# A change to a kernel

A Trainium2 kernel in raw Bass. Each change is traced through the code before it is run; then its result is given, and at the end why.

## The inputs

From the reference program:

~~~python
kernel_name = 'mk_flamingo_gated_d1_seqx_r4_7540d6'
~~~

The reference program's inputs, by name, type and shape:

~~~text
x: float32 [64, 128, 512]
ctx_512: float32 [64, 128, 128]
g_xattn: float32 [1]
g_ffn: float32 [1]
L0_ffn_Wr: float32 [512, 32]
L0_ffn_Wg: float32 [32, 512, 352]
L0_ffn_Wu: float32 [32, 512, 352]
L0_ffn_Wd: float32 [32, 352, 512]
L0_ffn_Wsg: float32 [512, 1408]
L0_ffn_Wsu: float32 [512, 1408]
L0_ffn_Wsd: float32 [1408, 512]
L0_ffn_Wse: float32 [512, 1]
~~~

## The kernel

This version passes the check below. Parts that the changes do not touch are left out, as marked.

~~~python
import concourse.bass as bass
from concourse import mybir
from contextlib import ExitStack
F32 = mybir.dt.float32
F32R = mybir.dt.float32r
U32 = mybir.dt.uint32
I32 = mybir.dt.int32
ALU = mybir.AluOpType
ACT = mybir.ActivationFunctionType
AX = mybir.AxisListType
NB, S, E = 64, 128, 512
NH, NKV, D = 32, 8, 16
G = NH // NKV
KC = E // 128
TOK = NB * S
NE, TOPK, CAP = 32, 4, 64
FE, FS = 352, 1408
FC = FS // 128
EPS = 1e-5
NC = 4
ROW = E + 2 * TOPK
TILE = 512
NT = TOK // TILE
TB = TILE // S
NPAIR = NE // 2
FEC = [(0, 128), (128, 128), (256, FE - 256)]
WCH = FS // (NB // 2)
def wait(eng, sem, value):
    if not isinstance(value, int) or value > 0:
        eng.wait_ge(sem, value)
def alone(eng, sem):
    eng.sem_inc(sem, 1)
class Count:
    def __init__(self, sem):
        self.sem, self.at, self.base, self.turn = sem, 0, 0, 0
    def inc(self, ins, n=1):
        self.at += n
        ins.then_inc(self.sem, n)
    def value(self):
        return self.base + self.at + self.turn
    def wait(self, eng):
        eng.wait_ge(self.sem, self.value())
# ... lines 43 to 50 left out
    def n(self):
        return 2 * self.pair + self.off
# ... lines 53 to 61 left out
def build(nc, x, ctx_in, g_xattn, g_ffn, Wr, Wg, Wu, Wd, Wsg, Wsu, Wsd, Wse, out):
    x_t = x
    out_rows = out.rearrange("b s e -> (b s) e")
    xn_dram = nc.dram_tensor("xn_rows", (TOK + 1, ROW), F32, kind="Internal").ap()
    xT_dram = nc.dram_tensor("xn_cols", (KC, 128, TOK), F32, kind="Internal").ap()
    stack = ExitStack()
    with stack:
        def maker(scope):
            def sb(name, shape, dt=F32):
                return scope.enter_context(nc.sbuf_tensor(name, shape, dt))
            def ps(name, shape, dt=F32):
                return scope.enter_context(nc.psum_tensor(name, shape, dt))
            def sem(name):
                return scope.enter_context(nc.semaphore(name))
            return sb, ps, sem
        sb, _, sem = maker(stack)
        ident = sb("ident", [128, 128])
# ... lines 79 to 86 left out
        WORK = TOK // 4
# ... lines 88 to 92 left out
        with ExitStack() as scope:
# ... lines 94 to 101 left out
            qt = [sb(f"qt{i}", [128, NC, G * 128], F32R) for i in range(2)]
            kt = [sb(f"kt{i}", [128, NC, 2 * 128], F32R) for i in range(2)]
            probs = [sb(f"probs{i}", [128, 2 * 512]) for i in range(4)]
            ot_sb = [sb(f"ot_sb{i}", [128, 512]) for i in range(2)]
            o_sb = sb("o_sb", [128, E])
            rec = sb("rec", [128, 16])
            x2 = [sb(f"x2_{i}", [128, E]) for i in range(2)]
# ... lines 109 to 113 left out
            st1, st2 = sb("st1", [128, 6]), sb("st2", [128, 6])
            mv1 = [sb(f"mv1_{i}", [128, 2]) for i in range(2)]
            mv2 = [sb(f"mv2_{i}", [128, 2]) for i in range(2)]
            ve1, rs1 = sb("ve1", [128, 1]), sb("rs1", [128, 1])
            ve2, rs2 = sb("ve2", [128, 1]), sb("rs2", [128, 1])
            mhalf = sb("mhalf", [128, 1])
            lg = [sb(f"lg{i}", [128, NE + 1]) for i in range(2)]
            v8 = [sb(f"v8_{i}", [128, 8]) for i in range(2)]
            i8 = sb("i8", [128, 8], U32)
            iota_e = sb("iota_e", [128, NE])
            idx_f = [sb(f"idx_f{i}", [128, TOPK]) for i in range(2)]
            is_top = [sb(f"is_top{i}", [128, TOPK, NE]) for i in range(2)]
            two_sum = sb("two_sum", [128, 2, NE])
            one_sum = sb("one_sum", [128, NE])
            gx, gf = sb("gx", [128, 1]), sb("gf", [128, 1])
            key_of = sb("key_of", [128, NB])
# ... lines 130 to 134 left out
            p_pv = ps("p_pv", [128, 512])
            p_ot = ps("p_ot", [128, 512])
# ... lines 137 to 146 left out
            spare_d, spare_p, spare_s = sem("spare_d"), sem("spare_p"), sem("spare_s")
# ... lines 148 to 150 left out
            rs1_done, rs2_done, qraw_done = sem("rs1_done"), sem("rs2_done"), sem("qraw_done")
            top_done, kept = sem("top_done"), sem("kept")
            stat1, stat2 = sem("stat1"), sem("stat2")
            ks_done, qs_done, xn_done = sem("ks_done"), sem("qs_done"), sem("xn_done")
            pool_chain, dve_chain = sem("pool_chain"), sem("dve_chain")
            tq_mm, k_mm, p1_mm, p2_mm = sem("tq_mm"), sem("k_mm"), sem("p1_mm"), sem("p2_mm")
            pv_mm, ot_mm, mt_mm = sem("pv_mm"), sem("ot_mm"), sem("mt_mm")
            xnT_mm, lg_mm = sem("xnT_mm"), sem("lg_mm")
            max_done, exp_done, tq_done = sem("max_done"), sem("exp_done"), sem("tq_done")
            kt_done, pv_done, mt_done = sem("kt_done"), sem("pv_done"), sem("mt_done")
            ot_done, x2_done, xnT_done, lg_done = sem("ot_done"), sem("x2_done"), sem("xnT_done"), sem("lg_done")
            FIRST, LAST = 7, 61
            def iterations(eng, body, count=None):
                for b in range(FIRST):
                    body(Batch((b - 1) // 2, b - 2 * ((b - 1) // 2)))
                start = count.at if count else 0
                with eng.Fori((FIRST - 1) // 2, (LAST - 1) // 2) as pair:
                    if count:
                        count.turn = (pair - (FIRST - 1) // 2) * count.per_turn
                    body(Batch(pair, 1))
                    body(Batch(pair, 2))
                if count:
                    assert count.at - start == count.per_turn, count.at - start
                    count.turn = 0
                    count.at = start + count.per_turn * ((LAST - FIRST) // 2)
                for b in range(LAST, NB + 4):
                    body(Batch((b - 1) // 2, b - 2 * ((b - 1) // 2)))
            def weights_load(B):
                return B.off == 1 and (not isinstance(B.pair, int) or 0 <= B.pair < NB // 2)
            def weights_split(B):
                return B.off == 2 and (not isinstance(B.pair, int) or 0 <= B.pair < NB // 2)
            def w_cols(tensor, pair):
                return tensor[:, :, :, :].rearrange("p w k n -> p (w k) n")[:, :, bass.ts(pair, WCH)]
            block = scope.enter_context(nc.Block())
            @block.sync
            def _(sp):
# ... lines 187 to 196 left out
                def body(B):
                    if isinstance(B.n, int) and B.n == 0:
                        load_in(B)
                        load_in(B + 1)
                        load_in(B + 2)
                    for c in range(NC):
                        b, h = (B - 1, 1) if c == 0 else (B, 0)
                        if c % 2 == 0 and b.ok:
                            wait(sp, mt_done, 2 * b.n + h + 1)
                            sp.dma_start(qt[b.par][0:65:64, 2 * h:2 * h + 2, :].bitcast(F32),
                                         mt[h][:, :].bitcast(F32)).then_inc(mrow_in[h], 16)
                        if c == 0:
                            if (B - 1).ok:
                                wait(sp, x2_done, (B - 1).n - 1)
                                sp.dma_start(xres[(B - 1).par][:, :], x_t[(B - 1).n]).then_inc(xres_in[(B - 1).par], 16)
                            if (B - 3).ok:
                                b = B - 3
                                wait(sp, xn_done, b.n + 1)
                                sp.dma_start(xn_dram[bass.ts(b.n, 128), 0:E], xn[b.par][:, :]).then_inc(xn_out[b.par], 16)
                        if c == 1:
                            if B.ok:
                                wait(sp, pv_mm, 2 * (B.n - 1))
                                if isinstance(B.n, int) and B.n < 2:
                                    sp.wait_ge(pads, 4)
                                sp.dma_start(vals[B.par][:, :, 0:D], ctx_in[B.n].rearrange("t (g d) -> t g d", d=D)).then_inc(v_in[B.par], 16)
                            if (B - 3).ok:
                                b = B - 3
                                wait(sp, xnT_done, b.n + 1)
                                alone(sp, spare_s)
                                sp.dma_start(xT_dram[:, :, bass.ts(b.n, 128)].rearrange("k p t -> p k t"), xnT[b.par][:, :, :]).then_inc(xnT_out[b.par], 16)
                        if c == 2 and (B + 3).ok:
                            load_in(B + 3)
                        if c == 2 and (B - 2).ok:
                            b = B - 2
                            wait(sp, x2_done, b.n + 1)
                            sp.dma_start(out_rows[bass.ts(b.n, 128), :], x2[b.par][:, :]).then_inc(x2_out[b.par], 16)
                    if weights_load(B):
                        wait(sp, wlo_done, B.pair)
                        alone(sp, spare_s)
                        for w, src in enumerate((Wsg, Wsu)):
                            sp.dma_start(wst[:, w, :, :], src.rearrange("(k p) n -> p k n", p=128)[:, :, bass.ts(B.pair, WCH)]).then_inc(wst_in, 16)
                    if isinstance(B.n, int) and B.n == LAST:
                        for i in range(2):
                            sp.wait_ge(xnT_out[i], 32)
                        sp.dma_start(x_first[:, :, :], xT_dram[:, :, 0:TILE].rearrange("k p t -> p k t")).then_inc(x_first_in, 16)
# ... lines 242 to 247 left out
            def _(pool):
# ... lines 249 to 254 left out
                nc.gpsimd.iota(iota_e[:, :], pattern=[[1, NE]], base=0, channel_multiplier=0,
                               allow_small_or_imprecise_dtypes=True).then_inc(id0, 1)
                pool.wait_ge(id0, 3)
                nc.gpsimd.iota(key_of[:, :], pattern=[[-S, NB]], base=TOK, channel_multiplier=-1,
                               allow_small_or_imprecise_dtypes=True).then_inc(id0, 1)
                pool.wait_ge(id0, 4)
                pool.wait_ge(pads, 8)
                chain = Count(pool_chain)
                def inverse_root(b, stat, mv, ve, rs, used, done):
                    pool.wait_ge(stat, b.n + 1)
                    alone(pool, spare_p)
                    chain.inc(nc.gpsimd.tensor_scalar(ve[:, :], mv[b.par][:, 1:2], EPS, None, ALU.add))
                    chain.wait(pool)
                    wait(pool, used, b.n)
                    alone(pool, spare_p)
                    nc.gpsimd.tensor_tensor(rs[:, :], ve[:, :], mhalf[:, :], ALU.pow).then_inc(done, 1)
                def k_stacks(b):
                    pool.wait_ge(kv_in[b.par], 16 * (b.half + 1))
                    wait(pool, k_mm, b.n)
                    alone(pool, spare_p)
                    kin = kv[b.par][:, :].rearrange("p (g d) -> p g d", d=D)
                    nc.gpsimd.tensor_scalar(ks[:, :, 16:32].bitcast(F32R), kin, 1.0, 0.0, ALU.mult, ALU.add)
                    chain.inc(nc.gpsimd.tensor_scalar(ks[:, :, 48:64].bitcast(F32R), kin, 1.0, 0.0, ALU.mult, ALU.add))
                    chain.wait(pool)
                    nc.gpsimd.tensor_tensor(ks[:, :, 32:48], kin, ks[:, :, 16:32], ALU.subtract).then_inc(ks_done, 1)
                def q_stacks(b):
                    pool.wait_ge(qraw_done, b.n + 1)
                    wait(pool, tq_mm, 4 * (b.n - 1))
                    alone(pool, spare_p)
                    def stack(part, g2):
                        return qs[b.par][:, :, :, g2, 16 * part:16 * part + 16]
                    def heads(g2):
                        return qraw[b.par][:, :].rearrange("p (c g i d) -> p c g i d", g=2, i=G, d=D)[:, :, g2, :, :]
                    for part in (1, 2):
                        for g2 in range(2):
                            last = nc.gpsimd.tensor_scalar(stack(part, g2).bitcast(F32R), heads(g2), 1.0, 0.0, ALU.mult, ALU.add)
                    chain.inc(last)
                    chain.wait(pool)
                    for g2 in range(2):
                        last = nc.gpsimd.tensor_tensor(stack(3, g2), heads(g2), stack(1, g2), ALU.subtract)
                    last.then_inc(qs_done, 1)
                def take_top(b):
                    pool.wait_ge(top_done, b.n + 1)
                    alone(pool, spare_p)
                    nc.gpsimd.tensor_copy(top_val[:, bass.ts(b.n, TOPK)], v8[b.par][:, 0:TOPK])
                    nc.gpsimd.tensor_copy(gate_z[:, bass.ts(b.n, 1)], lg[b.par][:, NE:NE + 1])
                    nc.gpsimd.tensor_copy(top_idx[:, bass.ts(b.n, TOPK)], idx_f[b.par][:, :])
                    nc.gpsimd.tensor_tensor(two_sum[:, :, :], is_top[b.par][:, 0:2, :], is_top[b.par][:, 2:4, :], ALU.add).then_inc(kept, 1)
                    pool.wait_ge(kept, b.n + 1)
                    alone(pool, spare_p)
                    chain.inc(nc.gpsimd.tensor_tensor(one_sum[:, :], two_sum[:, 0, :], two_sum[:, 1, :], ALU.add))
                    chain.wait(pool)
                    alone(pool, spare_p)
                    nc.gpsimd.tensor_tensor(chosen[:, bass.ts(b.n, 1), :].rearrange("p a e -> p (a e)"), one_sum[:, :],
                                            key_of[:, bass.ts(b.n, 1)].to_broadcast([128, NE]), ALU.mult)
                def body(B):
                    if isinstance(B.n, int) and B.n == 0:
                        inverse_root(B, stat1, mv1, ve1, rs1, qraw_done, rs1_done)
                        k_stacks(B)
                        q_stacks(B)
                        inverse_root(B + 1, stat1, mv1, ve1, rs1, qraw_done, rs1_done)
                    if (B + 1).ok:
                        k_stacks(B + 1)
                        q_stacks(B + 1)
                    if (B - 5).ok:
                        take_top(B - 5)
                    if (B + 2).ok:
                        inverse_root(B + 2, stat1, mv1, ve1, rs1, qraw_done, rs1_done)
                    if (B - 2).ok:
                        inverse_root(B - 2, stat2, mv2, ve2, rs2, xn_done, rs2_done)
                    if weights_split(B):
                        pool.wait_ge(whi_done, B.pair + 1)
                        alone(pool, spare_p)
                        nc.gpsimd.tensor_tensor(w_cols(wgu_l, B.pair), wst_cols, w_cols(wgu_h, B.pair).bitcast(F32), ALU.subtract).then_inc(wlo_done, 1)
                chain.per_turn = 2 * (1 + 1 + 1 + 1 + 1)
                iterations(pool, body, chain)
                take_top(Batch((NB - 2) // 2, 1))
            @block.scalar
            def _(act):
                act.wait_ge(g_in, 32)
                nc.scalar.activation(tanh_x[:, :], gx[:, :], ACT.Tanh).then_inc(tanh_done, 1)
                nc.scalar.activation(tanh_f[:, :], gf[:, :], ACT.Tanh).then_inc(tanh_done, 1)
                act.wait_ge(pads, 8)
                def k_evac(b):
                    act.wait_ge(k_mm, b.n + 1)
                    wait(act, p2_mm, 4 * (b.n - 1))
                    nc.scalar.activation(kt[b.par][0:64, :, 0:128], p_pv[0:64, :].rearrange("p (c t) -> p c t", c=NC), ACT.Copy)
                    nc.scalar.activation(kt[b.par][64:128, :, 128:256], p_pv[64:128, :].rearrange("p (c t) -> p c t", c=NC),
                                         ACT.Copy).then_inc(kt_done, 1)
                def q_evac(b, c):
                    act.wait_ge(tq_mm, 4 * b.n + c + 1)
                    wait(act, p2_mm, 4 * (b.n - 2) + c + 1)
                    nc.scalar.activation(qt[b.par][:, c, :], p_tq[:, :], ACT.Copy).then_inc(tq_done, 1)
                def pv_evac(b, s):
                    act.wait_ge(pv_mm, 2 * b.n + s + 1)
                    wait(act, ot_mm, 2 * (b.n - 1) + s + 1)
                    nc.scalar.activation(ot_sb[s][:, :], p_pv[:, :], ACT.Copy).then_inc(pv_done, 1)
                def body(B):
                    if isinstance(B.n, int) and B.n == 0:
                        k_evac(B)
                        q_evac(B, 0)
                    for c in range(NC):
                        b = B - 1
                        if b.ok:
                            act.wait_ge(p2_mm, 4 * b.n + c + 1)
                            wait(act, pv_mm, 2 * (b.n - 1) + c // 2 + 1)
                            nc.scalar.activation(probs[c][:, :], p_exp[:, :, :].rearrange("p a b -> p (a b)"), ACT.Exp,
                                                 scale=float(D) ** -0.5).then_inc(exp_done, 1)
                        b, h = (B - 1, 1) if c == 0 else (B, 0)
                        if c % 2 == 0 and b.ok:
                            act.wait_ge(mt_mm, 2 * b.n + h + 1)
                            wait(act, mrow_in[h], 16 * b.n)
                            nc.scalar.activation(mt[h][:, :], p_mt[:, :], ACT.Copy).then_inc(mt_done, 1)
                        if c == 1 and (B - 3).ok:
                            b = B - 3
                            act.wait_ge(xnT_mm, b.n + 1)
                            wait(act, xnT_out[b.par], 16 * b.half)
                            wait(act, lg_mm, b.n - 1)
                            nc.scalar.activation(xnT[b.par][:, :, :].rearrange("p k t -> p (k t)"), p_pv[:, :], ACT.Copy).then_inc(xnT_done, 1)
                        if c == 0 and (B - 2).ok:
                            pv_evac(B - 2, 1)
                        if c == 2 and (B - 1).ok:
                            pv_evac(B - 1, 0)
                        if c == 3 and (B + 1).ok:
                            k_evac(B + 1)
                        if c < 3 and B.ok:
                            q_evac(B, c + 1)
                        if c == 3 and (B + 1).ok:
                            q_evac(B + 1, 0)
                    if weights_split(B):
                        act.wait_ge(wst_in, 32 * (B.pair + 1))
                        nc.scalar.activation(w_cols(wgu_h, B.pair), wst_cols, ACT.Copy).then_inc(whi_done, 1)
                iterations(act, body)
            @block.vector
            def _(dve):
                for i in range(2):
                    nc.vector.memset(vals[i][:, :, 16:32], 0.0).then_inc(pads, 1)
                dve.wait_ge(pads, 2)
                for i in range(2):
# ... lines 394 to 405 left out
                def stats(source, st):
                    chain.inc(nc.vector.bn_stats(st[:, :], source))
                    return chain.value()
                def aggregate(b, st, count, mv, done):
                    dve.wait_ge(dve_chain, count)
                    alone(dve, spare_d)
                    nc.vector.bn_aggr(mv[b.par][:, :], st[:, :]).then_inc(done, 1)
                def stats_x(b):
                    dve.wait_ge(x_in[b.par], 16 * (b.half + 1))
                    return stats(xs[b.par][:, :], st1)
                def layer_norm(b, source, mv, rs, ready, target, done):
                    dve.wait_ge(ready, b.n + 1)
                    nc.vector.tensor_scalar(target[b.par][:, :], source[b.par][:, :], mv[b.par][:, 0:1], rs[:, 0:1],
                                            ALU.subtract, ALU.mult).then_inc(done, 1)
                def norm_x(b):
                    wait(dve, qs_done, b.n - 1)
                    layer_norm(b, xs, mv1, rs1, rs1_done, qraw, qraw_done)
                def p_out():
                    return p_ot[:, :].rearrange("p (i q r) -> p i q r", i=G, q=4)
                def invert_sums(b, s):
                    dve.wait_ge(ot_mm, 2 * b.n + s + 1)
                    chain.inc(nc.vector.reciprocal(rec[:, :].rearrange("p (i q) -> p i q", i=G), p_out()[:, :, :, D]))
                    return chain.value()
                def normalise(b, s, count):
                    dve.wait_ge(dve_chain, count)
                    if s == 0:
                        wait(dve, x2_done, b.n)
                    ov = o_sb[:, 256 * s:256 * s + 256].rearrange("p (q i d) -> p i q d", q=4, i=G)
                    rv = rec[:, :].rearrange("p (i q) -> p i q", i=G).unsqueeze(3).to_broadcast([128, G, 4, D])
                    nc.vector.tensor_tensor(ov, p_out()[:, :, :, 0:D], rv, ALU.mult).then_inc(ot_done, 1)
                def body(B):
                    if isinstance(B.n, int) and B.n == 0:
                        aggregate(B, st1, stats_x(B), mv1, stat1)
                        norm_x(B)
                        aggregate(B + 1, st1, stats_x(B + 1), mv1, stat1)
                    for c in range(NC):
                        if c == 2 and (B - 2).ok:
                            b = B - 2
                            dve.wait_ge(ot_done, 2 * b.n + 2)
                            dve.wait_ge(xres_in[b.par], 16 * (b.half + 1))
                            wait(dve, x2_out[b.par], 16 * b.half)
                            nc.vector.scalar_tensor_tensor(x2[b.par][:, :], o_sb[:, :], tanh_x[:, 0:1], xres[b.par][:, :],
                                                           ALU.mult, ALU.add).then_inc(x2_done, 1)
                        if c == 2 and (B - 4).ok:
                            b = B - 4
                            dve.wait_ge(lg_mm, b.n + 1)
                            wait(dve, kept, b.n - 1)
                            nc.vector.tensor_copy(lg[b.par][:, :], p_ot[:, 0:NE + 1]).then_inc(lg_done, 1)
                        if c == 1:
                            if (B - 2).ok:
                                inverted = invert_sums(B - 2, 1)
                            if (B + 2).ok:
                                aggregate(B + 2, st1, x_stats, mv1, stat1)
                            if (B - 2).ok:
                                normalise(B - 2, 1, inverted)
                        if c == 2 and (B - 2).ok:
                            dve.wait_ge(x2_done, (B - 2).n + 1)
                            x2_stats = stats(x2[B.par][:, :], st2)
                        if B.ok:
                            dve.wait_ge(p1_mm, 4 * B.n + c + 1)
                            if c % 2 == 0:
                                wait(dve, mt_mm, 2 * (B.n - 1) + c // 2 + 1)
                            nc.vector.tensor_reduce(negmax[c // 2][:, :].rearrange("p (g c i) -> p c i g", g=2, c=2)[:, c % 2, :, :],
                                                    p_max[:, :, :].rearrange("p a (h g t) -> p (a h) g t", g=2, t=128),
                                                    AX.X, ALU.max, negate=True).then_inc(max_done, 1)
                        if c == 0:
                            if (B + 1).ok:
                                norm_x(B + 1)
                            if (B + 2).ok:
                                x_stats = stats_x(B + 2)
                        if c == 2 and (B - 4).ok:
                            dve.wait_ge(lg_done, (B - 4).n + 1)
                            alone(dve, spare_d)
                            chain.inc(nc.vector.max(v8[B.par][:, :], lg[B.par][:, 0:NE]))
                            top_count = chain.value()
                        if c == 2 and (B - 2).ok:
                            aggregate(B - 2, st2, x2_stats, mv2, stat2)
                        if c == 2 and (B - 4).ok:
                            dve.wait_ge(dve_chain, top_count)
                            alone(dve, spare_d)
                            chain.inc(nc.vector.max_index(i8[:, :], v8[B.par][:, :], lg[B.par][:, 0:NE]))
                            top_count = chain.value()
                        if c == 3 and (B - 4).ok:
                            dve.wait_ge(dve_chain, top_count)
                            alone(dve, spare_d)
                            chain.inc(nc.vector.tensor_copy(idx_f[B.par][:, :], i8[:, 0:TOPK]))
                            top_count = chain.value()
                        if c == 3 and (B - 1).ok:
                            normalise(B - 1, 0, invert_sums(B - 1, 0))
                        if c == 3 and (B - 2).ok:
                            b = B - 2
                            wait(dve, xnT_mm, b.n - 1)
                            wait(dve, xn_out[b.par], 16 * b.half)
                            layer_norm(b, x2, mv2, rs2, rs2_done, xn, xn_done)
                        if c == 3 and (B - 4).ok:
                            dve.wait_ge(dve_chain, top_count)
                            alone(dve, spare_d)
                            nc.vector.tensor_tensor(is_top[B.par][:, :, :], iota_e[:, :].unsqueeze(1).to_broadcast([128, TOPK, NE]),
                                                    idx_f[B.par][:, :].unsqueeze(2).to_broadcast([128, TOPK, NE]), ALU.is_equal).then_inc(top_done, 1)
                chain.per_turn = 2 * (1 + 1 + 1 + 1 + 1 + 2)
                iterations(dve, body, chain)
            @block.tensor
            def _(pe):
                pe.wait_ge(consts, 1)
                pe.wait_ge(wr_in, 32)
                pe.wait_ge(pads, 8)
                mm, tr = nc.tensor.matmul, nc.tensor.transpose
                def k_cols(b):
                    pe.wait_ge(ks_done, b.n + 1)
                    wait(pe, pv_done, 2 * b.n - 3)
                    for c in range(NC):
                        last = tr(p_pv[:, 128 * c:128 * c + 128], ks[:, 2 * c:2 * c + 2, :].rearrange("p g r -> p (g r)"), ident[:, :])
                    last.then_inc(k_mm, 1)
# ... lines 519 to 524 left out
                def pv(b, s):
                    pe.wait_ge(exp_done, 4 * b.n + 2 * s + 2)
                    if s == 0:
                        pe.wait_ge(v_in[b.par], 16 * (b.half + 1))
                    wait(pe, pv_done, 2 * b.n + s)
                    if s == 1 and (b + 2).ok:
                        pe.wait_ge(kt_done, b.n + 3)
                    if s == 0 and (b - 2).ok:
                        pe.wait_ge(xnT_done, b.n - 1)
                    for q in range(4):
                        g = 4 * s + q
                        last = mm(p_pv[32 * q:32 * q + 32, :], vals[b.par][:, g, :],
                                  probs[2 * s + q // 2][:, 512 * (q % 2):512 * (q % 2) + 512], start=True, stop=True)
                    last.then_inc(pv_mm, 1)
                def o_cols(b, s):
                    pe.wait_ge(pv_done, 2 * b.n + s + 1)
                    wait(pe, ot_done, 2 * b.n + s)
                    if s == 0 and (b - 3).ok:
                        pe.wait_ge(lg_done, b.n - 2)
                    for i in range(G):
                        last = tr(p_ot[:, 128 * i:128 * i + 128], ot_sb[s][:, 128 * i:128 * i + 128], ident[:, :])
                    last.then_inc(ot_mm, 1)
                def body(B):
                    if isinstance(B.n, int) and B.n == 0:
                        k_cols(B)
                        q_cols(B, 0)
                    for c in range(NC):
# ... lines 552 to 560 left out
                        if c == 1 and (B - 3).ok:
                            b = B - 3
                            pe.wait_ge(xn_done, b.n + 1)
                            pe.wait_ge(pv_done, 2 * b.n + (4 if (b + 1).ok else 2))
                            wait(pe, xnT_done, b.n)
                            for k in range(KC):
                                last = tr(p_pv[:, 128 * k:128 * k + 128], xn[b.par][:, 128 * k:128 * k + 128], ident[:, :])
                            last.then_inc(xnT_mm, 1)
                        if c == 3 and (B + 1).ok:
                            k_cols(B + 1)
                        if c == 2 and (B - 1).ok:
                            pv(B - 1, 0)
                        if c == 2 and (B - 4).ok:
                            b = B - 4
                            pe.wait_ge(xnT_done, b.n + 1)
                            pe.wait_ge(ot_done, 2 * b.n + 6 if (b + 2).ok else 2 * NB)
                            wait(pe, lg_done, b.n)
                            for k in range(KC):
                                last = mm(p_ot[:, 0:NE + 1], xnT[b.par][:, k, :], wr[:, k, :], start=(k == 0), stop=(k == KC - 1))
                            last.then_inc(lg_mm, 1)
                        if c == 0 and (B - 2).ok:
                            pv(B - 2, 1)
                        if c == 1 and (B - 2).ok:
                            o_cols(B - 2, 1)
                        if c == 3 and (B - 1).ok:
                            o_cols(B - 1, 0)
                        b, h = (B - 1, 1) if c == 0 else (B, 0)
                        if c % 2 == 0 and b.ok:
                            pe.wait_ge(max_done, 4 * b.n + 2 * h + 2)
                            wait(pe, mt_done, 2 * b.n + h)
                            last = tr(p_mt[:, :], negmax[h][:, :], ident[:, :])
                            last.then_inc(mt_mm, 1)
                        if c < 3 and B.ok:
                            q_cols(B, c + 1)
# ... lines 595 to 605 left out
        with ExitStack() as scope:
# ... lines 607 to 654 left out
            ND = len(down_pieces)
# ... lines 656 to 678 left out
            LOOP = (2, NT - 2)
# ... lines 680 to 1029 left out
def hr(pair, f):
    return pair[f % 2]
_INS = ['x', 'ctx_512', 'g_xattn', 'g_ffn', 'L0_ffn_Wr', 'L0_ffn_Wg', 'L0_ffn_Wu', 'L0_ffn_Wd', 'L0_ffn_Wsg', 'L0_ffn_Wsu',
        'L0_ffn_Wsd', 'L0_ffn_Wse']
_OUTS = [((NB, S, E), 'float32')]
def kernel(**inputs):
# ... lines 1036 to 1041 left out
    for name in _INS:
        a = _np.ascontiguousarray(inputs[name])
        arrays[f"in_{name}_dram"] = a
        args.append(nc.dram_tensor(f"in_{name}_dram", a.shape, _mybir.dt.from_np(a.dtype), kind="ExternalInput").ap())
    for i, (shape, dtype) in enumerate(_OUTS):
        dt = _mybir.dt.from_np(_np.dtype(dtype))
        args.append(nc.dram_tensor(f"out_{i}_dram", shape, dt, kind="ExternalOutput").ap())
# ... lines 1049 to 1053 left out
~~~

## The check

Each version is built for the chip and then run in the instruction-level simulator with its race detector on. The run must end, and the outputs must be finite and agree with the reference within bounds. A version can fail by a data race, a semaphore race, a deadlock, NaN or inf, wrong values, a read of memory that it has not written, or a refusal by the build. The simulator fills memory that was never written with NaN and refuses most reads of bytes that still belong to an earlier tile.

## Change 1, to the kernel above

~~~diff
--- before.py
+++ after.py
@@ -102,7 +102,7 @@
             qt = [sb(f"qt{i}", [128, NC, G * 128], F32R) for i in range(2)]
             kt = [sb(f"kt{i}", [128, NC, 2 * 128], F32R) for i in range(2)]
             probs = [sb(f"probs{i}", [128, 2 * 512]) for i in range(4)]
-            ot_sb = [sb(f"ot_sb{i}", [128, 512]) for i in range(2)]
+            turned = [sb(f"turned{i}", [128, 16, 32]) for i in range(2)]
             o_sb = sb("o_sb", [128, E])
             rec = sb("rec", [128, 16])
             x2 = [sb(f"x2_{i}", [128, E]) for i in range(2)]
@@ -123,6 +123,7 @@
             iota_e = sb("iota_e", [128, NE])
             idx_f = [sb(f"idx_f{i}", [128, TOPK]) for i in range(2)]
             is_top = [sb(f"is_top{i}", [128, TOPK, NE]) for i in range(2)]
+            nm1, nm2 = sb("nm1", [128, 1]), sb("nm2", [128, 1])
             two_sum = sb("two_sum", [128, 2, NE])
             one_sum = sb("one_sum", [128, NE])
             gx, gf = sb("gx", [128, 1]), sb("gf", [128, 1])
@@ -154,7 +155,7 @@
             ks_done, qs_done, xn_done = sem("ks_done"), sem("qs_done"), sem("xn_done")
             pool_chain, dve_chain = sem("pool_chain"), sem("dve_chain")
             tq_mm, k_mm, p1_mm, p2_mm = sem("tq_mm"), sem("k_mm"), sem("p1_mm"), sem("p2_mm")
-            pv_mm, ot_mm, mt_mm = sem("pv_mm"), sem("ot_mm"), sem("mt_mm")
+            pv_mm, mt_mm = sem("pv_mm"), sem("mt_mm")
             xnT_mm, lg_mm = sem("xnT_mm"), sem("lg_mm")
             max_done, exp_done, tq_done = sem("max_done"), sem("exp_done"), sem("tq_done")
             kt_done, pv_done, mt_done = sem("kt_done"), sem("pv_done"), sem("mt_done")
@@ -209,10 +210,6 @@
                             if (B - 1).ok:
                                 wait(sp, x2_done, (B - 1).n - 1)
                                 sp.dma_start(xres[(B - 1).par][:, :], x_t[(B - 1).n]).then_inc(xres_in[(B - 1).par], 16)
-                            if (B - 3).ok:
-                                b = B - 3
-                                wait(sp, xn_done, b.n + 1)
-                                sp.dma_start(xn_dram[bass.ts(b.n, 128), 0:E], xn[b.par][:, :]).then_inc(xn_out[b.par], 16)
                         if c == 1:
                             if B.ok:
                                 wait(sp, pv_mm, 2 * (B.n - 1))
@@ -230,6 +227,10 @@
                             b = B - 2
                             wait(sp, x2_done, b.n + 1)
                             sp.dma_start(out_rows[bass.ts(b.n, 128), :], x2[b.par][:, :]).then_inc(x2_out[b.par], 16)
+                    if (B - 3).ok:
+                        b = B - 3
+                        wait(sp, xn_done, b.n + 1)
+                        sp.dma_start(xn_dram[bass.ts(b.n, 128), 0:E], xn[b.par][:, :]).then_inc(xn_out[b.par], 16)
                     if weights_load(B):
                         wait(sp, wlo_done, B.pair)
                         alone(sp, spare_s)
@@ -260,14 +261,17 @@
                 pool.wait_ge(id0, 4)
                 pool.wait_ge(pads, 8)
                 chain = Count(pool_chain)
-                def inverse_root(b, stat, mv, ve, rs, used, done):
+                def inverse_root(b, stat, mv, ve, rs, nm, used, done):
                     pool.wait_ge(stat, b.n + 1)
                     alone(pool, spare_p)
                     chain.inc(nc.gpsimd.tensor_scalar(ve[:, :], mv[b.par][:, 1:2], EPS, None, ALU.add))
                     chain.wait(pool)
                     wait(pool, used, b.n)
                     alone(pool, spare_p)
-                    nc.gpsimd.tensor_tensor(rs[:, :], ve[:, :], mhalf[:, :], ALU.pow).then_inc(done, 1)
+                    chain.inc(nc.gpsimd.tensor_tensor(rs[:, :], ve[:, :], mhalf[:, :], ALU.pow))
+                    chain.wait(pool)
+                    alone(pool, spare_p)
+                    nc.gpsimd.tensor_scalar(nm[:, :], mv[b.par][:, 0:1], rs[:, 0:1], -1.0, ALU.mult, ALU.mult).then_inc(done, 1)
                 def k_stacks(b):
                     pool.wait_ge(kv_in[b.par], 16 * (b.half + 1))
                     wait(pool, k_mm, b.n)
@@ -309,25 +313,26 @@
                                             key_of[:, bass.ts(b.n, 1)].to_broadcast([128, NE]), ALU.mult)
                 def body(B):
                     if isinstance(B.n, int) and B.n == 0:
-                        inverse_root(B, stat1, mv1, ve1, rs1, qraw_done, rs1_done)
+                        inverse_root(B, stat1, mv1, ve1, rs1, nm1, qraw_done, rs1_done)
                         k_stacks(B)
                         q_stacks(B)
-                        inverse_root(B + 1, stat1, mv1, ve1, rs1, qraw_done, rs1_done)
+                        inverse_root(B + 1, stat1, mv1, ve1, rs1, nm1, qraw_done, rs1_done)
                     if (B + 1).ok:
                         k_stacks(B + 1)
                         q_stacks(B + 1)
-                    if (B - 5).ok:
-                        take_top(B - 5)
+                    if (B - 6).ok:
+                        take_top(B - 6)
                     if (B + 2).ok:
-                        inverse_root(B + 2, stat1, mv1, ve1, rs1, qraw_done, rs1_done)
+                        inverse_root(B + 2, stat1, mv1, ve1, rs1, nm1, qraw_done, rs1_done)
                     if (B - 2).ok:
-                        inverse_root(B - 2, stat2, mv2, ve2, rs2, xn_done, rs2_done)
+                        inverse_root(B - 2, stat2, mv2, ve2, rs2, nm2, xn_done, rs2_done)
                     if weights_split(B):
                         pool.wait_ge(whi_done, B.pair + 1)
                         alone(pool, spare_p)
                         nc.gpsimd.tensor_tensor(w_cols(wgu_l, B.pair), wst_cols, w_cols(wgu_h, B.pair).bitcast(F32), ALU.subtract).then_inc(wlo_done, 1)
-                chain.per_turn = 2 * (1 + 1 + 1 + 1 + 1)
+                chain.per_turn = 2 * (2 + 2 + 1 + 1 + 1)
                 iterations(pool, body, chain)
+                take_top(Batch((NB - 2) // 2, 0))
                 take_top(Batch((NB - 2) // 2, 1))
             @block.scalar
             def _(act):
@@ -345,15 +350,23 @@
                     act.wait_ge(tq_mm, 4 * b.n + c + 1)
                     wait(act, p2_mm, 4 * (b.n - 2) + c + 1)
                     nc.scalar.activation(qt[b.par][:, c, :], p_tq[:, :], ACT.Copy).then_inc(tq_done, 1)
-                def pv_evac(b, s):
-                    act.wait_ge(pv_mm, 2 * b.n + s + 1)
-                    wait(act, ot_mm, 2 * (b.n - 1) + s + 1)
-                    nc.scalar.activation(ot_sb[s][:, :], p_pv[:, :], ACT.Copy).then_inc(pv_done, 1)
+                def norm_x(b):
+                    act.wait_ge(rs1_done, b.n + 1)
+                    wait(act, qs_done, b.n - 1)
+                    nc.scalar.activation(qraw[b.par][:, :], xs[b.par][:, :], ACT.Identity, bias=nm1[:, 0:1], scale=rs1[:, 0:1]).then_inc(qraw_done, 1)
+                def norm_x2(b):
+                    act.wait_ge(rs2_done, b.n + 1)
+                    wait(act, xnT_mm, b.n - 1)
+                    wait(act, xn_out[b.par], 16 * b.half)
+                    nc.scalar.activation(xn[b.par][:, :], x2[b.par][:, :], ACT.Identity, bias=nm2[:, 0:1], scale=rs2[:, 0:1]).then_inc(xn_done, 1)
                 def body(B):
                     if isinstance(B.n, int) and B.n == 0:
+                        norm_x(B)
                         k_evac(B)
                         q_evac(B, 0)
                     for c in range(NC):
+                        if c == 0 and (B + 1).ok:
+                            norm_x(B + 1)
                         b = B - 1
                         if b.ok:
                             act.wait_ge(p2_mm, 4 * b.n + c + 1)
@@ -370,17 +383,20 @@
                             act.wait_ge(xnT_mm, b.n + 1)
                             wait(act, xnT_out[b.par], 16 * b.half)
                             wait(act, lg_mm, b.n - 1)
-                            nc.scalar.activation(xnT[b.par][:, :, :].rearrange("p k t -> p (k t)"), p_pv[:, :], ACT.Copy).then_inc(xnT_done, 1)
-                        if c == 0 and (B - 2).ok:
-                            pv_evac(B - 2, 1)
-                        if c == 2 and (B - 1).ok:
-                            pv_evac(B - 1, 0)
+                            nc.scalar.activation(xnT[b.par][:, :, :].rearrange("p k t -> p (k t)"), p_ot[:, :], ACT.Copy).then_inc(xnT_done, 1)
+                        if c == 0 and (B - 3).ok:
+                            norm_x2(B - 3)
                         if c == 3 and (B + 1).ok:
                             k_evac(B + 1)
                         if c < 3 and B.ok:
                             q_evac(B, c + 1)
                         if c == 3 and (B + 1).ok:
                             q_evac(B + 1, 0)
+                        if c == 3 and (B - 4).ok:
+                            b = B - 4
+                            act.wait_ge(lg_mm, b.n + 1)
+                            wait(act, kept, b.n - 1)
+                            nc.scalar.activation(lg[b.par][:, :], p_ot[:, 0:NE + 1], ACT.Copy).then_inc(lg_done, 1)
                     if weights_split(B):
                         act.wait_ge(wst_in, 32 * (B.pair + 1))
                         nc.scalar.activation(w_cols(wgu_h, B.pair), wst_cols, ACT.Copy).then_inc(whi_done, 1)
@@ -412,55 +428,81 @@
                     nc.vector.bn_aggr(mv[b.par][:, :], st[:, :]).then_inc(done, 1)
                 def stats_x(b):
                     dve.wait_ge(x_in[b.par], 16 * (b.half + 1))
+                    wait(dve, stat1, b.n)
                     return stats(xs[b.par][:, :], st1)
-                def layer_norm(b, source, mv, rs, ready, target, done):
-                    dve.wait_ge(ready, b.n + 1)
-                    nc.vector.tensor_scalar(target[b.par][:, :], source[b.par][:, :], mv[b.par][:, 0:1], rs[:, 0:1],
-                                            ALU.subtract, ALU.mult).then_inc(done, 1)
-                def norm_x(b):
-                    wait(dve, qs_done, b.n - 1)
-                    layer_norm(b, xs, mv1, rs1, rs1_done, qraw, qraw_done)
-                def p_out():
-                    return p_ot[:, :].rearrange("p (i q r) -> p i q r", i=G, q=4)
+                def turn(b, s):
+                    dve.wait_ge(pv_mm, 2 * b.n + s + 1)
+                    wait(dve, ot_done, 2 * (b.n - 1) + s + 1)
+                    nc.vector.transpose(turned[s][:, :, :].rearrange("p n r -> p (n r)"), p_pv[:, :]).then_inc(pv_done, 1)
                 def invert_sums(b, s):
-                    dve.wait_ge(ot_mm, 2 * b.n + s + 1)
-                    chain.inc(nc.vector.reciprocal(rec[:, :].rearrange("p (i q) -> p i q", i=G), p_out()[:, :, :, D]))
+                    dve.wait_ge(pv_done, 2 * b.n + s + 1)
+                    wait(dve, ot_done, 2 * b.n + s)
+                    chain.inc(nc.vector.reciprocal(rec[:, :], turned[s][:, :, D]))
                     return chain.value()
                 def normalise(b, s, count):
                     dve.wait_ge(dve_chain, count)
                     if s == 0:
                         wait(dve, x2_done, b.n)
-                    ov = o_sb[:, 256 * s:256 * s + 256].rearrange("p (q i d) -> p i q d", q=4, i=G)
-                    rv = rec[:, :].rearrange("p (i q) -> p i q", i=G).unsqueeze(3).to_broadcast([128, G, 4, D])
-                    nc.vector.tensor_tensor(ov, p_out()[:, :, :, 0:D], rv, ALU.mult).then_inc(ot_done, 1)
+                    ov = o_sb[:, 256 * s:256 * s + 256].rearrange("p (n d) -> p n d", d=D)
+                    rv = rec[:, :].unsqueeze(2).to_broadcast([128, 16, D])
+                    nc.vector.tensor_tensor(ov, turned[s][:, :, 0:D], rv, ALU.mult).then_inc(ot_done, 1)
+                def top_eight(b):
+                    dve.wait_ge(lg_done, b.n + 1)
+                    wait(dve, kept, b.n - 1)
+                    alone(dve, spare_d)
+                    chain.inc(nc.vector.max(v8[b.par][:, :], lg[b.par][:, 0:NE]))
+                    return chain.value()
+                def top_places(b, count):
+                    dve.wait_ge(dve_chain, count)
+                    alone(dve, spare_d)
+                    chain.inc(nc.vector.max_index(i8[:, :], v8[b.par][:, :], lg[b.par][:, 0:NE]))
+                    return chain.value()
+                def top_numbers(b, count):
+                    dve.wait_ge(dve_chain, count)
+                    wait(dve, kept, b.n - 1)
+                    alone(dve, spare_d)
+                    chain.inc(nc.vector.tensor_copy(idx_f[b.par][:, :], i8[:, 0:TOPK]))
+                    return chain.value()
+                def top_mask(b, count):
+                    dve.wait_ge(dve_chain, count)
+                    alone(dve, spare_d)
+                    nc.vector.tensor_tensor(is_top[b.par][:, :, :], iota_e[:, :].unsqueeze(1).to_broadcast([128, TOPK, NE]),
+                                            idx_f[b.par][:, :].unsqueeze(2).to_broadcast([128, TOPK, NE]), ALU.is_equal).then_inc(top_done, 1)
                 def body(B):
                     if isinstance(B.n, int) and B.n == 0:
                         aggregate(B, st1, stats_x(B), mv1, stat1)
-                        norm_x(B)
                         aggregate(B + 1, st1, stats_x(B + 1), mv1, stat1)
                     for c in range(NC):
+                        if c == 0 and (B - 2).ok:
+                            turn(B - 2, 1)
+                        if c == 1:
+                            if (B - 2).ok:
+                                inverted = invert_sums(B - 2, 1)
+                            if (B + 2).ok:
+                                wait(dve, rs1_done, B.n + 1)
+                                aggregate(B + 2, st1, x_stats, mv1, stat1)
+                            if (B - 5).ok:
+                                top_count = top_places(B - 5, top_count)
+                            if (B - 2).ok:
+                                normalise(B - 2, 1, inverted)
                         if c == 2 and (B - 2).ok:
                             b = B - 2
                             dve.wait_ge(ot_done, 2 * b.n + 2)
                             dve.wait_ge(xres_in[b.par], 16 * (b.half + 1))
                             wait(dve, x2_out[b.par], 16 * b.half)
+                            wait(dve, xn_done, b.n - 1)
                             nc.vector.scalar_tensor_tensor(x2[b.par][:, :], o_sb[:, :], tanh_x[:, 0:1], xres[b.par][:, :],
                                                            ALU.mult, ALU.add).then_inc(x2_done, 1)
-                        if c == 2 and (B - 4).ok:
-                            b = B - 4
-                            dve.wait_ge(lg_mm, b.n + 1)
-                            wait(dve, kept, b.n - 1)
-                            nc.vector.tensor_copy(lg[b.par][:, :], p_ot[:, 0:NE + 1]).then_inc(lg_done, 1)
-                        if c == 1:
-                            if (B - 2).ok:
-                                inverted = invert_sums(B - 2, 1)
-                            if (B + 2).ok:
-                                aggregate(B + 2, st1, x_stats, mv1, stat1)
-                            if (B - 2).ok:
-                                normalise(B - 2, 1, inverted)
+                            dve.wait_ge(x2_done, b.n + 1)
+                            x2_stats = stats(x2[b.par][:, :], st2)
+                        if c == 2 and (B - 1).ok:
+                            turn(B - 1, 0)
+                        if c == 2 and (B - 5).ok:
+                            top_count = top_numbers(B - 5, top_count)
+                        if c == 3 and (B - 5).ok:
+                            top_mask(B - 5, top_count)
                         if c == 2 and (B - 2).ok:
-                            dve.wait_ge(x2_done, (B - 2).n + 1)
-                            x2_stats = stats(x2[B.par][:, :], st2)
+                            aggregate(B - 2, st2, x2_stats, mv2, stat2)
                         if B.ok:
                             dve.wait_ge(p1_mm, 4 * B.n + c + 1)
                             if c % 2 == 0:
@@ -469,41 +511,16 @@
                                                     p_max[:, :, :].rearrange("p a (h g t) -> p (a h) g t", g=2, t=128),
                                                     AX.X, ALU.max, negate=True).then_inc(max_done, 1)
                         if c == 0:
-                            if (B + 1).ok:
-                                norm_x(B + 1)
                             if (B + 2).ok:
                                 x_stats = stats_x(B + 2)
-                        if c == 2 and (B - 4).ok:
-                            dve.wait_ge(lg_done, (B - 4).n + 1)
-                            alone(dve, spare_d)
-                            chain.inc(nc.vector.max(v8[B.par][:, :], lg[B.par][:, 0:NE]))
-                            top_count = chain.value()
-                        if c == 2 and (B - 2).ok:
-                            aggregate(B - 2, st2, x2_stats, mv2, stat2)
-                        if c == 2 and (B - 4).ok:
-                            dve.wait_ge(dve_chain, top_count)
-                            alone(dve, spare_d)
-                            chain.inc(nc.vector.max_index(i8[:, :], v8[B.par][:, :], lg[B.par][:, 0:NE]))
-                            top_count = chain.value()
-                        if c == 3 and (B - 4).ok:
-                            dve.wait_ge(dve_chain, top_count)
-                            alone(dve, spare_d)
-                            chain.inc(nc.vector.tensor_copy(idx_f[B.par][:, :], i8[:, 0:TOPK]))
-                            top_count = chain.value()
+                            if (B - 5).ok:
+                                top_count = top_eight(B - 5)
                         if c == 3 and (B - 1).ok:
                             normalise(B - 1, 0, invert_sums(B - 1, 0))
-                        if c == 3 and (B - 2).ok:
-                            b = B - 2
-                            wait(dve, xnT_mm, b.n - 1)
-                            wait(dve, xn_out[b.par], 16 * b.half)
-                            layer_norm(b, x2, mv2, rs2, rs2_done, xn, xn_done)
-                        if c == 3 and (B - 4).ok:
-                            dve.wait_ge(dve_chain, top_count)
-                            alone(dve, spare_d)
-                            nc.vector.tensor_tensor(is_top[B.par][:, :, :], iota_e[:, :].unsqueeze(1).to_broadcast([128, TOPK, NE]),
-                                                    idx_f[B.par][:, :].unsqueeze(2).to_broadcast([128, TOPK, NE]), ALU.is_equal).then_inc(top_done, 1)
-                chain.per_turn = 2 * (1 + 1 + 1 + 1 + 1 + 2)
+                chain.per_turn = 2 * (1 + 1 + 1 + 1 + 1 + 1 + 1)
                 iterations(dve, body, chain)
+                last_batch = Batch((NB - 2) // 2, 1)
+                top_mask(last_batch, top_numbers(last_batch, top_places(last_batch, top_eight(last_batch))))
             @block.tensor
             def _(pe):
                 pe.wait_ge(consts, 1)
@@ -529,21 +546,12 @@
                     wait(pe, pv_done, 2 * b.n + s)
                     if s == 1 and (b + 2).ok:
                         pe.wait_ge(kt_done, b.n + 3)
-                    if s == 0 and (b - 2).ok:
-                        pe.wait_ge(xnT_done, b.n - 1)
                     for q in range(4):
-                        g = 4 * s + q
-                        last = mm(p_pv[32 * q:32 * q + 32, :], vals[b.par][:, g, :],
-                                  probs[2 * s + q // 2][:, 512 * (q % 2):512 * (q % 2) + 512], start=True, stop=True)
+                        heads = probs[2 * s + q // 2][:, 512 * (q % 2):512 * (q % 2) + 512].rearrange("p (i s) -> p i s", i=G)
+                        for j in range(4):
+                            last = mm(p_pv[32 * j:32 * j + 32, 128 * q:128 * q + 128], vals[b.par][:, 4 * s + q, :],
+                                      heads[:, :, 32 * j:32 * j + 32], start=True, stop=True)
                     last.then_inc(pv_mm, 1)
-                def o_cols(b, s):
-                    pe.wait_ge(pv_done, 2 * b.n + s + 1)
-                    wait(pe, ot_done, 2 * b.n + s)
-                    if s == 0 and (b - 3).ok:
-                        pe.wait_ge(lg_done, b.n - 2)
-                    for i in range(G):
-                        last = tr(p_ot[:, 128 * i:128 * i + 128], ot_sb[s][:, 128 * i:128 * i + 128], ident[:, :])
-                    last.then_inc(ot_mm, 1)
                 def body(B):
                     if isinstance(B.n, int) and B.n == 0:
                         k_cols(B)
@@ -561,29 +569,22 @@
                         if c == 1 and (B - 3).ok:
                             b = B - 3
                             pe.wait_ge(xn_done, b.n + 1)
-                            pe.wait_ge(pv_done, 2 * b.n + (4 if (b + 1).ok else 2))
-                            wait(pe, xnT_done, b.n)
+                            wait(pe, lg_done, b.n - 1)
                             for k in range(KC):
-                                last = tr(p_pv[:, 128 * k:128 * k + 128], xn[b.par][:, 128 * k:128 * k + 128], ident[:, :])
+                                last = tr(p_ot[:, 128 * k:128 * k + 128], xn[b.par][:, 128 * k:128 * k + 128], ident[:, :])
                             last.then_inc(xnT_mm, 1)
                         if c == 3 and (B + 1).ok:
                             k_cols(B + 1)
                         if c == 2 and (B - 1).ok:
                             pv(B - 1, 0)
-                        if c == 2 and (B - 4).ok:
+                        if c == 3 and (B - 4).ok:
                             b = B - 4
-                            pe.wait_ge(xnT_done, b.n + 1)
-                            pe.wait_ge(ot_done, 2 * b.n + 6 if (b + 2).ok else 2 * NB)
-                            wait(pe, lg_done, b.n)
+                            pe.wait_ge(xnT_done, b.n + (2 if (b + 1).ok else 1))
                             for k in range(KC):
                                 last = mm(p_ot[:, 0:NE + 1], xnT[b.par][:, k, :], wr[:, k, :], start=(k == 0), stop=(k == KC - 1))
                             last.then_inc(lg_mm, 1)
                         if c == 0 and (B - 2).ok:
                             pv(B - 2, 1)
-                        if c == 1 and (B - 2).ok:
-                            o_cols(B - 2, 1)
-                        if c == 3 and (B - 1).ok:
-                            o_cols(B - 1, 0)
                         b, h = (B - 1, 1) if c == 0 else (B, 0)
                         if c % 2 == 0 and b.ok:
                             pe.wait_ge(max_done, 4 * b.n + 2 * h + 2)
~~~

### Trace

**Step 1. Hunks.**
- `ot_sb` becomes `turned[2]`, [128,16,32]. `nm1`, `nm2` are added and `ot_mm` is dropped.
- SP: the `xn_dram` store moves from c==0 to the end of the body.
- Pool: `inverse_root` gains a third op writing `nm` and carrying `done`. `take_top` lags 6 bodies, with an added tail. `per_turn` is 14.
- ACT: `pv_evac` goes. `norm_x`, `norm_x2` and the `lg` copy arrive. `xnT` is read from `p_ot`.
- DVE: `turn` reads `p_pv`, and `rec`/`o_sb` are computed from `turned`. The layer norms leave. The top-k chain lags 5, with a tail.
- PE: `pv` becomes 16 matmuls. `o_cols` goes. The xn transposes write `p_ot`, and logits move to c==3.

**Step 2. Counts.** Does `per_turn` match? A Pool body has 2+2 (`inverse_root` twice), 1 `k_stacks`, 1 `q_stacks` and 1 `take_top`, so 7 and 14 per turn. A DVE body has `stats_x`, two `invert_sums`, x2 stats, `top_eight`, `top_places` and `top_numbers`, so 7 and 14 again. FIRST=7 makes B-6=1 valid. Both agree.

**Step 3. New PV layout.** For (q,j) the output is `p_pv[32j:32j+32, 128q:128q+128]`, stationary [128,32], moving [128,4,32] at columns (i, token 32j..). Block (j, n=4q+i) holds r by token. The 32×32 block transpose puts token 32j+t on the partition and r at free 32n+r, giving `turned[token, 4q+i, r]`. The sum sits at r=16=D, matching `turned[s][:, :, D]`. `o_sb` column 256s+16(4q+i)+d equals the old `(q i d)` order. M=32 starts at 0/32/64/96, each within one bank. Every matmul has start=True and none adds to another's columns, so bit clearing does no harm. The moving operand has three dims against a two-dim output with 128 elements on each side. Whether the builder compares shapes is not visible; this is a residual risk.

**Step 4. `p_pv` handover.** The writers are `k_cols` and `pv`; the readers are `k_evac` (ACT) and `turn` (DVE). At B=10: `pv(8,1)` waits `pv_done>=17` (`turn(8,0)`) and `kt_done>=11` (`k_evac(10)`). `pv(9,0)` waits `pv_done>=18`. `k_cols(11)` waits `pv_done>=19`, which is `turn(9,0)`. At the start, `pv(0,0)` in body 1 follows `k_evac(1)`; it waits `exp_done>=2`, incremented by ACT after `k_evac(1)` in its strict FIFO. In body 64 `pv(63,0)` waits `pv_done>=126`. The bank has one user at a time.

**Step 5. `p_ot` handover.** Transposes of b wait `lg_done>=b-1`; logits of b wait `xnT_done>=b+2`. At B=10: transposes(7) wait `lg_done>=6` (batch 5's copy), and logits(5) had waited `xnT_done>=7`, covering evacuation(6). Logits(6) at c==3 wait 8, evacuation(7). What about b=1 in body 4, where `wait(pe, lg_done, 0)` emits nothing? Evacuation(0) is in ACT body 3 c==1; `pe.wait_ge(xn_done, 2)` is met by `norm_x2(1)`, later on ACT. The Trainium skill's PSUM page calls ScalarE's queue strict FIFO, so that increment follows the read. At b=63, `(b+1).ok` is false and the wait is 64, reachable.

**Step 6. Layer norm on ACT.** `nm = mean*rs*-1`, so Identity gives rs·x − mean·rs, the same value to rounding. `scale` and `bias` are [128,1] SBUF pointers, which ScalarE accepts. `rs`/`nm` are rewritten after `wait(pool, used, b.n)`, i.e. norm(b-1) finished. In the third op, the chain wait orders `rs`. Is `mv` safe until then? `mv1[B.par]` is rewritten after `rs1_done>=B+1`, now signalled by the `nm` op. `mv2` of B-2 is rewritten after `wait(dve, xn_done, b.n - 1)`, which implies `rs2_done` for B-4. Guarded.

**Step 7. Norm operands.** `x2` of b is rewritten by b+2 after `xn_done>=b+1`, so ACT's read is over. `xn` waits `xnT_mm>=b-1` and `xn_out`. `qraw` waits `qs_done>=b-1`. `xs` reload is in `load_in`, left out; if it waits `qraw_done`, that still implies the statistics read, through `rs1_done` and `stat1`. SP's final drain is left out too.

**Step 8. DVE buffers.** `turn(b,s)` waits `ot_done>=2(b-1)+s+1`, past `normalise(b-1,s)`. `invert_sums` waits `pv_done>=2b+s+1` for the same-engine read and `ot_done>=2b+s` for `rec`. `normalise(b,0)` waits `x2_done>=b` before touching `o_sb`. `stats_x` waits `stat1>=b` for `st1`. For `st2`, the wait on `x2_done`, incremented after the previous aggregate in FIFO order, precedes the stats. VectorE may read PSUM; `turn` writes fp32 SBUF.

**Step 9. Top-k.** `lg[b.par]` is rewritten after `kept>=b-1`, meaning `take_top(b-2)` and the DVE reads before it are over. `v8`, `idx_f` and `is_top` have the same bound through `top_eight` and `top_numbers`. `i8` is protected by the chain wait in `top_mask`. Tails: body 67 handles 62 on DVE and 61 on Pool; DVE then does 63, Pool 62 and 63. `Batch((NB-2)//2,0)` is 62. DVE's last `kept>=62` is met by Pool's `take_top(61)` in body 67.

**Step 10. Is there a cycle?** Body 10:
- ACT `norm_x(11)` needs `rs1_done>=12`, from Pool body 9, needing DVE `stat1>=12` in body 9 c==1, which needs `rs1_done>=10`.
- `norm_x2(7)` needs `rs2_done>=8`, Pool body 9, from DVE body 9 c==2.
- DVE `turn(8,1)` needs PE c==0, which needs `exp_done>=36`, ACT body 9.
- DVE `turn(9,0)` precedes reduce(10,2); PE's `pv(9,0)` needs `exp_done>=38`, ACT c==1, and not that maximum on the printed lines.
- ACT's `lg(6)` needs `kept>=5`, i.e. `take_top(4)` in Pool body 10, placed before `inverse_root(12)`; it needs `top_mask(4)`, DVE body 9 c==3, and `qraw_done>=12`, ACT c==0.
- SP's late `xn` store needs ACT c==0 of the same body; the next `norm_x2` of that parity comes two bodies on.

Start: `norm_x(0)` precedes `k_evac(0)`, and Pool's `inverse_root(1)` needs `qraw_done>=1`; reachable. Lines 552–560 and `q_cols` are left out, but no printed dependence closes a loop.

**Step 11. Leftovers.** `turned` has `ot_sb`'s bytes; `nm` adds next to nothing. `ot_mm` and `ot_sb` have no printed use left. `qraw_done`, `xn_done`, `lg_done` and `pv_done` each have one incrementing engine.

**Step 12. Weighing.** No fault is found. The riskiest access is transposes(1) overwriting `p_ot` after evacuation(0), closed by `pe.wait_ge(xn_done, b.n + 1)` through ACT's order. The three-dim moving operand and the hidden PE lines keep some doubt. The forecast is that the version passes.

Verdict before the run: it passes the check (chance of passing: 77 in 100).

### Result

The version failed with a data race.

~~~text
PsumBankConflict: PSUM bank conflict (core 0): Activation READ(p_ot) and the earlier PE WRITE(p_ot) both use PSUM bank 6, partitions 0-31, and nothing orders them: the earlier instruction is PE instruction #5504 and engine Activation is only synchronized with PE instructions through #5500.
Prior Instruction I-4239 :  PE Matmult out=[dt.float32@p_ot_set:[[512, 128], [1, 33]]] in=[dt.float32@wr_set+99:[[132, 128], [1, 33]], dt.float32@xnT1_set+384:[[512, 128], [1, 128]]] start_tensor_calc=False stop_tensor_calc=True tile_size=(128, 128) tile_position=(0, 0)  update:S[lg_mm]++1
Current Instruction I-1817 : ACT Activation wait:S[kept]>=61 out=[dt.float32@lg0_set:[[33, 128], [1, 33]]] in=[dt.float32@p_ot_set:[[512, 128], [1, 33]], 0, 1, 0] func=ActivationFunctionType.Copy  update:S[lg_done]++1
~~~

## Trying a fix

Step 5 stopped at "reachable" for b=63. The ACT instruction waits `kept>=61` and writes `lg0`, so it is batch 62's logits copy. The PE matmul reads `xnT1` and updates `lg_mm`: the last of batch 63's logits. It already wrote `p_ot[:, 0:NE + 1]` while that copy was unordered. For b below 63, `xnT_done>=b+2` means evacuation(b+1), which follows ACT's `lg(b-1)` copy in program order. For b=63 the change's wait gives 64. Evacuation(63) supplies that in ACT body 66 at c==1, before the `lg(62)` copy at c==3. PE body 67 can therefore overwrite batch 62. The dropped `wait(pe, lg_done, b.n)` set this off. A repair must order the copy of b-1 before these matmuls; the transposes need no change, since they wait `lg_done>=b-1`.

~~~diff
--- before.py
+++ after.py
@@ -581,4 +581,5 @@
                             b = B - 4
                             pe.wait_ge(xnT_done, b.n + (2 if (b + 1).ok else 1))
+                            wait(pe, lg_done, b.n)
                             for k in range(KC):
                                 last = mm(p_ot[:, 0:NE + 1], xnT[b.par][:, k, :], wr[:, k, :], start=(k == 0), stop=(k == KC - 1))
~~~

At b=63 PE now waits `lg_done>=63`, incremented by the `lg(62)` copy itself. That copy needs `lg_mm>=63` from PE body 66 and `kept>=61` from `take_top(60)`, so neither depends on batch 63's logits. For smaller b the new wait is already implied by `xnT_done`. No count or buffer changes. The remaining risk is a fault in the tails or the next phase that this race hid; the printed tail waits all resolve, so passing is likely. Chance of passing: 90 in 100.

The patched version passed the check.

The run confirms that the restored wait removes the conflict and that no further fault shows; the patched version was not run on a chip. The patch cures the fault. For b from 1 to 62 the wait adds no order, because transposes(b+1) already waited `lg_done>=b` on PE. Only at b=63 does it hold PE back, and the overlap given up there is the race itself. No part of the change is lost, and no other printed place needs mending.

## Why change 1 failed

The rule, from the kernel's code and the Trainium skill's PSUM page: two engines that use one bank and quadrant need a semaphore between them. Before the change, `wait(pe, lg_done, b.n)` ordered every logits group from b=1 on after the copy of the one before.

A chip is exposed too. Nothing holds PE back while ACT waits on `kept`, so logits may be overwritten, and an overlap in time raises `PSUM_COLLISION` with mostly wrong reads (not run).

The trace in hindsight. Step 5 went wrong. It ended "At b=63, `(b+1).ok` is false and the wait is 64, reachable." It tested only whether the wait could be met, not what it ordered. In its B=10 example, transposes(7) wait `lg_done>=6` before logits(6). The last batch has no such cover.

The printed guard `if c == 1 and (B - 3).ok` is false in body 67, so no transposes precede logits(63). The removed line `wait(pe, lg_done, b.n)` stood in the diff. The value 64 had also been met already for logits(62). Listing PE's printed waits after logits(62) would have shown no `lg_done`; in the patched version it is there.

Step 12 falls with it. It named transposes(1) as the riskiest access and found no fault. Steps 2 and 4 and the counts in steps 9 and 10 hold on recount.

To carry over. When a direct wait is dropped because a neighbouring stage of the next batch already waits, run the last batch by hand, where that stage is skipped. Ask what each remaining wait orders, not only whether it can be met.
